# A change to a kernel

A Trainium2 kernel in raw Bass. Each change is traced through the code before it is run; then its result is given, and at the end why.

## The inputs

The reference program's inputs, by name, type and shape:

~~~text
x: float32 [2, 1024, 256]
ctx_1024: float32 [2, 77, 256]
L0_attn_Wq: float32 [256, 256]
L0_attn_bq: float32 [256]
L0_attn_Wk: float32 [256, 256]
L0_attn_bk: float32 [256]
L0_attn_Wv: float32 [256, 256]
L0_attn_bv: float32 [256]
L0_attn_q_scale: float32 [16]
L0_attn_q_bias: float32 [16]
L0_attn_k_scale: float32 [16]
L0_attn_k_bias: float32 [16]
L0_attn_v_scale: float32 [16]
L0_attn_v_bias: float32 [16]
L0_attn_Wo: float32 [256, 256]
L0_attn_bo: float32 [256]
L0_xattn_Wq: float32 [256, 256]
L0_xattn_bq: float32 [256]
L0_xattn_Wk: float32 [256, 256]
L0_xattn_bk: float32 [256]
L0_xattn_Wv: float32 [256, 256]
L0_xattn_bv: float32 [256]
L0_xattn_Wo: float32 [256, 256]
L0_xattn_bo: float32 [256]
L0_ffn_router_w: float32 [8, 256]
L0_ffn_router_b: float32 [8]
L0_ffn_expert_w: float32 [8, 256, 256]
L0_ffn_expert_b: float32 [8, 256]
L1_attn_qkv_w: float32 [256, 768]
L1_attn_qkv_b: float32 [768]
L1_attn_out_w: float32 [256, 256]
L1_attn_out_b: float32 [256]
L1_xattn_Wq: float32 [256, 256]
L1_xattn_bq: float32 [256]
L1_xattn_Wk: float32 [256, 256]
L1_xattn_bk: float32 [256]
L1_xattn_Wv: float32 [256, 256]
L1_xattn_bv: float32 [256]
L1_xattn_gamma: float32 [256]
L1_xattn_beta: float32 [256]
L1_ffn_Wr: float32 [256, 8]
L1_ffn_br: float32 [8]
L1_ffn_W1: float32 [8, 256, 1024]
L1_ffn_b1: float32 [8, 1024]
L1_ffn_W2: float32 [8, 1024, 256]
L1_ffn_b2: float32 [8, 256]
~~~

## The kernel

This version passes the check below. Parts that the changes do not touch are left out, as marked.

~~~python
from contextlib import ExitStack
import concourse.bass as bass
from concourse import mybir
F32 = mybir.dt.float32
BF16 = mybir.dt.bfloat16
I32 = mybir.dt.int32
U32 = mybir.dt.uint32
ALU = mybir.AluOpType
ACT = mybir.ActivationFunctionType
AX = mybir.AxisListType
P = 128
B, S, D = 2, 1024, 256
KD = D // P
NH, HD = 16, 16
T = B * S // P
TB = T // B
C = 77
E, F = 8, 1024
KF = F // P
BANK = 512
G = 4
NG = NH // G
NU = B * NG
# ... lines 24 to 27 left out
NSLOT = len(QUERY_PARTS)
KS = NSLOT * HD
KM = KS + 2
NST = 3
PR = 8
SCALE = HD ** -0.5
# ... lines 34 to 36 left out
NTB = 4
# ... lines 38 to 40 left out
class Region:
    def __init__(self, arena, size):
        self.arena, self.size, self.at = arena, size, 0
    def f32(self, n):
        a = self.at
        self.at += n
        assert self.at <= self.size, (self.at, self.size)
# ... lines 48 to 50 left out
def fills(causal):
    out = []
    for i in range(TB):
        keys = (i + 1) * P if causal else S
        for k in range(0, keys, BANK):
            out.append((i, k // BANK, min(BANK, keys - k)))
    return out
def build(nc, a, out):
    ctx = ExitStack()
    with ctx:
        sems = {}
        KEPT = ("const", "w_in", "xw_in", "kblk", "xv", "xs_clear", "x_in", "out", "e0_x")
        def sem(name):
            if name not in sems:
                sems[name] = nc.alloc_semaphore(name)
            return sems[name]
        SIZE = 53200
        arena = ctx.enter_context(nc.sbuf_tensor("arena", [P, SIZE], F32))
        PS = ctx.enter_context(nc.psum_tensor("banks", [P, 8, BANK], F32))
# ... lines 70 to 72 left out
        parts_dram = [scratch(f"parts{l}", [2, NPART, B * D, S], BF16) for l in range(2)]
        v_dram = [scratch(f"v{l}", [NU, P, TB, G * SLOT]) for l in range(2)]
# ... lines 75 to 79 left out
        hT = R.f32(KD * B * S).rearrange("p (k n) -> p k n", k=KD)
        ident = R.f32(P)
        identb = R.bf16(P)
# ... lines 83 to 85 left out
        future = R.bf16(P)
        futureT = R.bf16(P)
# ... lines 88 to 91 left out
        count = R.f32(32)
        order = R.f32(E)
        hmask = R.f32(8)
        base_mark = R.at
# ... lines 96 to 112 left out
        work_mark = R.at
        W0_IN, XW_IN, W_IN = 16 * 12, 16 * (8 + 2 * 5), 16 * 13
        CONST = 17
        def prepare(block):
            R.at = work_mark
# ... lines 118 to 129 left out
            def _(sp):
# ... lines 131 to 136 left out
                for i, n in enumerate(("Wq", "Wk", "Wv")):
                    load(w_qkv[0][:, 0:KD, i * D:(i + 1) * D], a[f"L0_attn_{n}"].rearrange("(k p) n -> p k n", p=P), "w0_in")
                for i, n in enumerate(("bq", "bk", "bv")):
                    load(w_qkv[0][:, 2, i * D:(i + 1) * D], a[f"L0_attn_{n}"].partition_broadcast(P), "w0_in")
                for i, n in enumerate("qkv"):
# ... lines 142 to 169 left out
            def _(pool):
# ... lines 171 to 178 left out
                pool.iota(count, pattern=[[1, 32]], base=0, channel_multiplier=0,
# ... lines 180 to 189 left out
                pool.affine_select(out=future, in_=tmp, compare_op=ALU.is_ge, fill=MASKED, base=0,
                                   pattern=[[-1, P]], channel_multiplier=1).then_inc(sem("const"), 1)
                pool.affine_select(out=futureT, in_=tmp, compare_op=ALU.is_ge, fill=MASKED, base=0,
# ... lines 193 to 196 left out
                pool.tensor_copy(identb, ident).then_inc(sem("const"), 1)
            @block.vector
            def _(dve):
                dve.wait_ge(sem("w0_in"), W0_IN)
                flat = w_qkv[0].rearrange("p k (h d) -> p (k h) d", d=HD)
                dve.tensor_reduce(cmean, flat, AX.X, ALU.add).then_inc(sem("centre"), 1)
# ... lines 203 to 208 left out
            def _(pe):
# ... lines 210 to 227 left out
                for l in range(2):
                    for half in range(KD):
                        if n >= 2:
                            pe.wait_ge(sem("kt"), n - 1)
# ... lines 232 to 247 left out
            def _(dve):
# ... lines 249 to 261 left out
                for l in range(2):
                    for half in range(KD):
# ... lines 264 to 266 left out
                        dve.tensor_scalar(kt_raw[:, 0, :], PS[:, 3 + n % 2, 0:B * C], xk_b[l][:, half:half + 1], None,
                                          ALU.add).then_inc(sem("kt"), 1)
                        dve.wait_ge(sem("kt"), n + 1)
# ... lines 270 to 364 left out
        def qkv0(block):
            s = "q0"
            R.at = work_mark
            parts = [R.bf16(NPART * 4 * S).rearrange("p (n c t) -> p n c t", n=NPART, c=4) for _ in range(B)]
# ... lines 369 to 371 left out
            ub = [R.f32(BANK) for _ in range(3)]
# ... lines 373 to 380 left out
            def _(pe):
                pe.wait_ge(sem("centre"), 3)
                for i in range(T + 4):
                    if i < T:
# ... lines 385 to 388 left out
                        for n0, nw in ((0, BANK), (BANK, 3 * D - BANK)):
                            for k in range(KD):
                                mm = pe.matmul(PS[:, b0 + n0 // BANK, 0:nw], hT[:, k, i * P:(i + 1) * P],
                                               w_qkv[0][:, k, n0:n0 + nw], start=(k == 0), stop=(k == KD - 1))
                        mm.then_inc(sem(s + "_ps"), 1)
                    if i >= 4:
                        t = i - 4
                        pe.wait_ge(sem(s + "_n"), t + 1)
# ... lines 397 to 402 left out
            def _(dve):
                dve.wait_ge(sem("centre"), 3)
                for i in range(T + 2):
# ... lines 406 to 413 left out
                    if 1 <= i <= T:
                        t = i - 1
                        dve.wait_ge(sem(s + "_sq"), t + 1)
                        dve.tensor_reduce(ss[t % 4], sq[t % 2].rearrange("p (h d) -> p h d", d=HD), AX.X,
# ... lines 418 to 434 left out
            def _(pool):
                for v in vt:
                    pool.memset(v[:, :, HD:SLOT], 1.0).then_inc(sem(s + "_vpad"), 1)
                def norm(t):
# ... lines 439 to 446 left out
                    pool.tensor_tensor(c3[:, 0:2], c3[:, 0:2], ln_bias[:, 0:2].unsqueeze(2).to_broadcast([P, 2, NH, HD]),
                                       ALU.add).then_inc(sem(s + "_n"), 1)
# ... lines 449 to 474 left out
        def qkv1(block):
            s = "q1"
            R.at = work_mark
            parts = [R.bf16(NPART * 4 * S).rearrange("p (n c t) -> p n c t", n=NPART, c=4) for _ in range(B)]
            u_bufs = [R.f32(BANK) for _ in range(3)]
            vt = [R.f32(NH * SLOT).rearrange("p (h s) -> p h s", h=NH) for _ in range(2)]
            def where(i):
                b, m, half = i // 8, (i % 8) // 2, i % 2
                return b, m, half
            def source(i):
                b, m, half = where(i)
                return PS[:, 4 + i % 2, :], b_qk1[:, m:m + 1], s + "_ps", i + 1
            def dest(i, n):
                b, m, half = where(i)
                return parts[b][:, n, m, half * BANK:(half + 1) * BANK]
            act_split, pool_split = split_chunks(s, parts, u_bufs, source, dest)
            @block.tensor
            def _(pe):
                pe.wait_ge(sem("w_in"), W_IN)
                pe.wait_ge(sem("ln3_hT"), T)
                for i in range(16):
                    b, m, half = where(i)
                    if i >= 2:
                        pe.wait_ge(sem(s + "_s1"), i - 1)
                    for k in range(KD):
                        mm = pe.matmul(PS[:, 4 + i % 2, :], w_qkv[1][:, k, m * P:(m + 1) * P],
                                       hT[:, k, b * S + half * BANK:b * S + (half + 1) * BANK],
                                       start=(k == 0), stop=(k == KD - 1))
                    mm.then_inc(sem(s + "_ps"), 1)
                    if i >= 2:
                        pe.wait_ge(sem(s + "_v"), i - 1)
                    for k in range(KD):
                        mm = pe.matmul(PS[:, i % 2, 0:D], hT[:, k, i * P:(i + 1) * P], w_qkv[1][:, k, 2 * D:3 * D],
                                       start=(k == 0), stop=(k == KD - 1))
                    mm.then_inc(sem(s + "_vps"), 1)
            @block.scalar
            def _(act):
                act.wait_ge(sem("w_in"), W_IN)
                for i in range(17):
                    act_split(act, i)
            @block.gpsimd
            def _(pool):
                pool.wait_ge(sem("e0_x"), T)
                for v in vt:
                    pool.memset(v[:, :, HD:SLOT], 1.0).then_inc(sem(s + "_vpad"), 1)
                for i in range(17):
                    pool_split(pool, i)
            @block.vector
            def _(dve):
                dve.wait_ge(sem("w_in"), W_IN)
                for t in range(T):
                    dve.wait_ge(sem(s + "_vps"), t + 1)
                    if t >= 2:
                        dve.wait_ge(sem(f"{s}_vst{t % 2}"), 16 * (t // 2))
                    else:
                        dve.wait_ge(sem(s + "_vpad"), 2)
                    dve.tensor_tensor(vt[t % 2][:, :, 0:HD], PS[:, t % 2, 0:D].rearrange("p (h d) -> p h d", d=HD),
                                      w_qkv[1][:, 2, 2 * D:3 * D].rearrange("p (h d) -> p h d", d=HD),
                                      ALU.add).then_inc(sem(s + "_v"), 1)
            @block.sync
            def _(sp):
                for t in range(T):
                    sp.wait_ge(sem(s + "_v"), t + 1)
                    b = t // TB
                    sp.dma_start(v_dram[1][b * NG:(b + 1) * NG, :, t % TB, :].rearrange("g p n -> p g n"),
                                 vt[t % 2].rearrange("p (g j) s -> p g (j s)", g=NG)).then_inc(sem(f"{s}_vst{t % 2}"), 16)
                for b in range(B):
                    store_parts(sp, s, 1, b, parts)
        def attention(block, l, causal):
            s, q = f"a{l}", f"q{l}"
            R.at = work_mark
            qst = [R.bf16(G * S).rearrange("p (j t) -> p j t", j=G) for _ in range(NST)]
            kst = [R.bf16(G * S).rearrange("p (j t) -> p j t", j=G) for _ in range(NST)]
            spare = hT.rearrange("p k n -> p (k n)")
            VW = TB * G * SLOT
            vst = [spare[:, r * VW:(r + 1) * VW].rearrange("p (t j s) -> p t j s", t=TB, j=G) for r in range(NST)]
            prob = [R.f32(S) for _ in range(PR)]
            osb = spare[:, NST * VW:NST * VW + S]
            m2 = R.f32(G * TB * 2).rearrange("p (j t a) -> p j t a", j=G, a=2)
            mx = R.f32(G * TB).rearrange("p (j t) -> p j t", j=G)
            mh = R.bf16(2 * G * TB)
            mhl = mh.rearrange("p (c j t) -> p c j t", c=2, j=G)
            mT = R.bf16(P)
            rs = R.f32(TB * G).rearrange("p (t j) -> p t j", t=TB)
# ... lines 559 to 573 stand in the diff
            def _(sp):
                def load(u):
                    r = u % NST
                    if u >= NST:
                        sp.wait_ge(sem(s + "_pv"), (u - NST + 1) * TB)
                    for slot in range(NSLOT):
                        for st, qk, part in ((qst, 0, QUERY_PARTS[slot]), (kst, 1, KEY_PARTS[slot])):
                            sp.dma_start(st[r][slot * HD:(slot + 1) * HD],
                                         parts_dram[l][qk, part].rearrange("(u j d) t -> u d j t", j=G, d=HD)[u]
                                         ).then_inc(sem(f"{s}_in{r}"), 16)
                    sp.dma_start(vst[r].rearrange("p t j s -> p (t j s)"),
                                 v_dram[l].rearrange("u p t n -> u p (t n)")[u]).then_inc(sem(f"{s}_in{r}"), 16)
                sp.wait_ge(sem(q + "_parts"), PARTS_ST)
                for r in range(2):
                    sp.wait_ge(sem(f"{q}_vst{r}"), 16 * T // 2)
                for u in range(NST):
                    load(u)
                sp.wait_ge(sem(s + "_ones"), NST)
                for u in range(NU):
                    sp.wait_ge(sem(s + "_mT"), u + 1)
                    sp.dma_start(qst[u % NST][KS:KM], mT[0:2 * G * TB]).then_inc(sem(s + "_rows"), 16)
                    if 1 <= u <= NU - NST:
# ... lines 596 to 702 stand in the diff
                    act.copy(osb, opsum).then_inc(sem(s + "_o"), 1)
                unit(0, first=True)
                with act.Fori(1, NU) as u:
                    unit(u)
                copy_out(NU - 1)
            @block.vector
            def _(dve):
# ... lines 710 to 716 stand in the diff
                    dve.wait_ge(sem(s + "_mx"), u + 1)
                    dve.tensor_scalar(mhl[:, 0], mx, -1.0, None, ALU.mult).then_inc(sem(s + "_mhi"), 1)
# ... lines 719 to 730 stand in the diff
                    dve.reciprocal(rs, o[:, :, :, HD]).then_inc(sem(s + "_rs"), 1)
                    dve.wait_ge(sem(s + "_rs"), u + 1)
                    PW = TB * P
                    dst = ctx[:, pair * PW:(pair + 1) * PW] if isinstance(pair, int) else ctx[:, bass.ds(pair * PW, PW)]
                    dst = dst.rearrange("p (t a j d) -> p t a j d", t=TB, a=2, j=G)[:, :, half]
                    dve.tensor_tensor(dst, o[:, :, :, 0:HD],
                                      rs.unsqueeze(3).to_broadcast([P, TB, G, HD]), ALU.mult).then_inc(sem(s + "_n"), 1)
                dve.wait_ge(sem(q + "_parts"), PARTS_ST)
                for r in range(2):
                    dve.wait_ge(sem(f"{q}_vst{r}"), 16 * T // 2)
                for r in range(NST):
                    dve.memset(kst[r][KS:KM].rearrange("p j t -> p (j t)"), 1.0).then_inc(sem(s + "_ones"), 1)
                dve.memset(m2.rearrange("p j t a -> p (j t a)"), LOWEST).then_inc(sem(s + "_m2"), 1)
                dve.wait_ge(sem(s + "_m2"), 1)
                dve.nop().then_inc(sem(s + "_n"), 1)
                for f in range(NF):
                    reduce(0, f)
                maxima(0, first=True)
                for f in range(AHEAD):
                    reduce(1, f)
                def unit(u, pair=None, half=None, before_last=False):
                    for f in range(AHEAD, NF):
                        reduce(u + 1, f)
                        if f == OUT_FILL and pair is not None:
                            normalize(u - 1, pair, half)
                    maxima(u + 1)
                    if not before_last:
                        for f in range(AHEAD):
                            reduce(u + 2, f)
                unit(0)
                with dve.Fori(0, NU // 2 - 2) as i:
                    unit(i * 2 + 1, i, 0)
                    unit(i * 2 + 2, i, 1)
                unit(NU - 3, NU // 2 - 2, 0)
                unit(NU - 2, NU // 2 - 2, 1, before_last=True)
                normalize(NU - 2, NU // 2 - 1, 0)
                normalize(NU - 1, NU // 2 - 1, 1)
        def project(block, l):
            s, at, lns = f"p{l}", f"a{l}", ("ln0", "ln3")[l]
            R.at = work_mark
            ct = [R.f32(KD * P).rearrange("p (k n) -> p k n", k=KD) for _ in range(2)]
            blocks = ctx.rearrange("p (b k t n) -> p b k t n", b=B, k=KD, t=TB)
            @block.tensor
            def _(pe):
                pe.wait_ge(sem("w_in"), W_IN)
                pe.wait_ge(sem(at + "_n"), NU + 1)
                def turn(t):
                    if t >= 2:
                        pe.wait_ge(sem(s + "_ct"), t - 1)
                    for k in range(KD):
                        mm = pe.transpose(PS[:, t % 2, k * P:(k + 1) * P], blocks[:, t // TB, k, t % TB, :], ident)
                    mm.then_inc(sem(s + "_ctp"), 1)
                turn(0)
                for t in range(T):
                    if t + 1 < T:
                        turn(t + 1)
                    pe.wait_ge(sem(s + "_ct"), t + 1)
                    if t >= 2:
                        pe.wait_ge(sem(s + "_x"), t - 1)
                    for k in range(KD):
                        mm = pe.matmul(PS[:, 2 + t % 2, 0:D], ct[t % 2][:, k, :], w_out[l][:, k, :],
                                       start=(k == 0), stop=(k == KD - 1))
                    mm.then_inc(sem(s + "_y"), 1)
            @block.scalar
            def _(act):
                for t in range(T):
                    act.wait_ge(sem(s + "_ctp"), t + 1)
                    if t >= 2:
                        act.wait_ge(sem(s + "_y"), t - 1)
                    act.copy(ct[t % 2], PS[:, t % 2, 0:D].rearrange("p (k n) -> p k n", k=KD)).then_inc(sem(s + "_ct"), 1)
            @block.vector
            def _(dve):
                dve.wait_ge(sem(lns + "_xb"), 1)
                for t in range(T):
                    dve.wait_ge(sem(s + "_y"), t + 1)
                    dve.tensor_tensor(x[:, t, :], x[:, t, :], PS[:, 2 + t % 2, 0:D], ALU.add).then_inc(sem(s + "_x"), 1)
        def cross(block, l, top):
            s, lns = f"x{l}", ("ln1", "ln4")[l]
            R.at = work_mark
            cell = R.f32(2 * 10).rearrange("p (r n) -> p r n", r=2)
# ... lines 811 to 827 left out
            def late(v):
                return not isinstance(v, int) or v > 0
            def inside(t):
                return not isinstance(t, int) or 0 <= t < T
            def each(body):
# ... lines 833 to 842 left out
            def _(pe):
# ... lines 844 to 856 left out
                def scores(t, r, b):
# ... lines 858 to 860 left out
                    for h0, hn, bank, col in GROUPS:
                        kb = kblk[l][:, b, h0 // 8, h0 % 8:h0 % 8 + hn, :]
                        mm = pe.matmul(PS[:, bank, col:col + hn * C], qt[r][:, h0 // 8, :],
                                       kb.rearrange("p j c -> p (j c)"), start=True, stop=True)
# ... lines 865 to 873 left out
                def context(t, r, b):
# ... lines 875 to 877 left out
                    for g in range(NG):
                        for j in range(G):
                            mm = pe.matmul(PS[SLOT * j:SLOT * (j + 1), OB, g * P:(g + 1) * P], xv[l][0:C, b, g * G + j, :],
                                           wT[r][0:C, g * G + j, :], start=True, stop=True)
                    mm.then_inc(sem(s + "_op"), 1)
                def turn_context(t, r):
                    pe.wait_ge(sem(s + "_ot"), t + 1)
                    if late(t):
                        pe.wait_ge(sem(s + "_n"), t)
# ... lines 887 to 889 left out
                def output(t, r):
                    pe.wait_ge(sem(s + "_n"), t + 1)
# ... lines 892 to 920 left out
            def _(act):
# ... lines 922 to 932 left out
                def body(act, t, r):
                    o = 1 - r
                    if top and inside(t - 1):
                        act.wait_ge(sem(s + "_d2"), t)
                        act.activation(left[o], left[o], ACT.Exp, scale=SCALE).then_inc(sem(s + "_e2"), 1)
# ... lines 938 to 942 left out
                    if top and inside(t + 1):
# ... lines 944 to 947 left out
                        for c0, bank, nb, w in OUTS:
                            act.copy(sc[o].rearrange("p h c -> p (h c)")[:, c0:c0 + nb * w].rearrange("p (a n) -> p a n", a=nb),
                                     PS[:, bank:bank + nb, 0:w]).then_inc(sem(s + "_scout"), 1)
# ... lines 951 to 953 left out
                    if inside(t):
                        act.wait_ge(sem(s + "_d"), t + 1)
                        act.activation(ex[r], ex[r], ACT.Exp, scale=SCALE if top else 1.0).then_inc(sem(s + "_e"), 1)
# ... lines 957 to 966 left out
                each(body)(act)
            @block.gpsimd
            def _(pool):
# ... lines 970 to 984 left out
                each(body)(pool)
            @block.vector
            def _(dve):
# ... lines 988 to 1011 left out
                def maxima(t, r):
# ... lines 1013 to 1015 left out
                    for c0, bank, nb, w in OUTS:
                        dve.tensor_scalar(sc[r].rearrange("p h c -> p (h c)")[:, c0:c0 + nb * w].rearrange("p (a n) -> p a n", a=nb),
                                          PS[:, bank:bank + nb, 0:w], -3.4028234e38, None, ALU.max).then_inc(sem(s + "_scout"), 1)
                    dve.wait_ge(sem(s + "_scout"), t * 2 + 2)
                    dve.tensor_reduce(m8[r][:, 0, :, 0], sc[r], AX.X, ALU.max).then_inc(sem(s + "_m"), 1)
                def normalize(t, r):
# ... lines 1022 to 1032 left out
                    dve.tensor_tensor(cx[r].rearrange("p (h d) -> p h d", h=NH), o[:, :, 0:HD],
                                      rs[r].unsqueeze(2).to_broadcast([P, NH, HD]), ALU.mult).then_inc(sem(s + "_n"), 1)
                def body(dve, t, r):
# ... lines 1036 to 1046 left out
                    if l == 0 and inside(t - 3):
                        dve.wait_ge(sem(s + "_y"), t - 2)
                        row = x[:, t - 3, :] if isinstance(t, int) else x[:, bass.ds(t - 3, 1), :].rearrange("p a d -> p (a d)")
                        dve.tensor_tensor(row, row, PS[:, QB, D:2 * D], ALU.add).then_inc(sem(s + "_xd"), 1)
                each(body)(dve)
            if l == 1:
                @block.sync
                def _(sp):
                    def store(t, r):
                        sp.wait_ge(sem(s + "_n"), t + 1)
# ... lines 1057 to 1101 left out
        def moe(block, l, free_sem, free_val):
            s, lns = f"e{l}", ("ln2", "ln5")[l]
            big = l == 1
            R.at = base_mark if big else work_mark
# ... lines 1106 to 1113 left out
            c1, c2, c3 = R.f32(E), R.f32(E), R.f32(E)
# ... lines 1115 to 1144 left out
            bias_rows = [scratch(f"bias{l}{i}", [NPART, n], BF16) for i, (_, _, _, _, n) in enumerate(bias_names)]
# ... lines 1146 to 1208 left out
            def _(act):
                act.wait_ge(sem(s + "_ld"), 1)
                act.activation(tb, ta, ACT.Exp).then_inc(sem(s + "_le"), 1)
            @block.vector
            def _(dve):
# ... lines 1214 to 1234 left out
                link(dve.tensor_reduce(m1, lg, AX.X, ALU.max))
# ... lines 1236 to 1239 left out
                link(dve.tensor_reduce(posf, lg, AX.X, ALU.max))
# ... lines 1241 to 1243 left out
                link(dve.tensor_reduce(m1, tb, AX.X, ALU.add))
# ... lines 1245 to 1249 left out
                while d < T:
# ... lines 1251 to 1256 left out
                link(dve.tensor_scalar(c1, total, 1.0 / P, None, ALU.mult))
                link(dve.tensor_tensor(cmp1[:, 0:E, :], c1.unsqueeze(2).to_broadcast([P, E, T]),
                                       count[:, 0:T].unsqueeze(1).to_broadcast([P, E, T]), ALU.is_gt))
                link(dve.tensor_reduce(nt, cmp1[:, 0:E, :], AX.X, ALU.add))
                a0, a1 = nt, c2
                d = 1
                while d < E:
# ... lines 1264 to 1269 left out
                link(dve.tensor_tensor(c1, ends, nt, ALU.subtract))
                link(dve.tensor_scalar(c1, c1, float(P), None, ALU.mult))
                link(dve.tensor_tensor(lg, cur, tot, ALU.subtract))
                link(dve.tensor_tensor(lg, lg, c1.unsqueeze(1).to_broadcast(te), ALU.add))
                link(dve.tensor_tensor(lg, lg, PS[:, 6, 0:T * E].rearrange("p (t e) -> p t e", t=T), ALU.add))
                link(dve.tensor_tensor(lg, lg, oh, ALU.mult))
                link(dve.tensor_reduce(posf, lg, AX.X, ALU.add))
                dve.tensor_copy(posi, posf).then_inc(sem(s + "_pos"), 1)
                ee = cmp1.rearrange("p e j -> p (e j)")[:, 0:24 * E].rearrange("p (s e) -> p s e", s=24)
                link(dve.tensor_tensor(ee, ends.unsqueeze(1).to_broadcast([P, 24, E]),
                                       count[:, 0:24].unsqueeze(2).to_broadcast([P, 24, E]), ALU.is_le))
                link(dve.tensor_reduce(eidf, ee, AX.X, ALU.add))
# ... lines 1282 to 1284 left out
            def _(pool):
# ... lines 1286 to 1288 left out
                for t in range(T):
                    pool.indirect_dma_start(
                        out=xs_dram[l], out_offset=bass.IndirectOffsetOnAxis(ap=posi[:, t:t + 1], axis=0),
                        in_=h[:, t, :], in_offset=None).then_inc(sem(s + "_sc"), 16)
# ... lines 1293 to 1303 left out
            def late(v):
                return not isinstance(v, int) or v > 0
            def inside(t):
                return not isinstance(t, int) or 0 <= t < NS
            def each(eng, body):
# ... lines 1309 to 1317 left out
            def expert(t):
                return eid[0:1, t:t + 1] if isinstance(t, int) else eid[0:1, bass.ds(t, 1)]
            @block.sync
            def _(sp):
                sp.wait_ge(sem(s + "_sc"), 16 * T)
# ... lines 1323 to 1329 left out
                AHEAD = NTB + 1
                for t in range(AHEAD):
                    load(t, t % NTB)
                for t in range(NTB):
                    load(t + AHEAD, (t + AHEAD) % NTB)
                    store(t, t)
                with sp.Fori(1, (NS - AHEAD) // NTB) as i:
                    for r in range(NTB):
                        load(i * NTB + r + AHEAD, (r + AHEAD) % NTB)
                        store(i * NTB + r, r)
                for t in range((NS - AHEAD) // NTB * NTB, NS):
                    if t + AHEAD < NS:
                        load(t + AHEAD, (t + AHEAD) % NTB)
                    store(t, t % NTB)
            @block.tensor
            def _(pe):
# ... lines 1346 to 1358 left out
                def hidden(t, r):
# ... lines 1360 to 1363 left out
                    for half in range(2):
                        ps = PS[:, 2 + half, :]
                        for k in range(KD):
                            pe.matmul(ps, xsT[r][:, k, :], W1[:, bass.ds(e * (KD * F) + k * F + half * BANK, BANK)],
                                      start=(k == 0), stop=False)
                        mm = pe.matmul(ps, onesb[0:NPART, :], b1[:, bass.ds(e * F + half * BANK, BANK)], start=False, stop=True)
# ... lines 1370 to 1400 left out
                each(pe, step)
            @block.scalar
            def _(act):
# ... lines 1404 to 1420 left out
                each(act, step)
            @block.vector
            def _(dve):
# ... lines 1424 to 1434 left out
                each(dve, step)
# ... lines 1436 to 1439 left out
        with nc.Block() as block:
# ... lines 1441 to 1444 left out
            attention(block, 0, causal=False)
# ... lines 1446 to 1453 left out
        with nc.Block() as block:
# ... lines 1455 to 1457 left out
            attention(block, 1, causal=True)
# ... lines 1459 to 1469 left out
def kernel(**inputs):
# ... lines 1471 to 1476 left out
    for name, value in inputs.items():
# ... lines 1478 to 1480 left out
    out = nc.dram_tensor("decoded", (B, S, D), F32, kind="ExternalOutput").ap()
# ... lines 1482 to 1484 left out
~~~

## The check

Each version is built for the chip and then run in the instruction-level simulator with its race detector on. The run must end, and the outputs must be finite and agree with the reference within bounds. A version can fail by a data race, a semaphore race, a deadlock, NaN or inf, wrong values, a read of memory that it has not written, or a refusal by the build. The simulator fills memory that was never written with NaN and refuses most reads of bytes that still belong to an earlier tile.

## Change 1, to the kernel above

~~~diff
--- before.py
+++ after.py
@@ -559,15 +559,22 @@
             head_fills = fills(causal)
             unit_fills = [(j, *f) for j in range(G) for f in head_fills]
             NF = len(unit_fills)
-            RING = NF + 2
-            STEPS = G * TB
+            NBK = 3
+            RING = -(-(NF + 1) // NBK) * NBK
             AHEAD = NF // 4
-            assert RING % 2 == 0
-            score = [PS[:, 2:4, :].rearrange("p a n -> p (a n)"), PS[:, 4:6, :].rearrange("p a n -> p (a n)")]
+            items = []
+            for kt in range(TB):
+                lo = kt * P if causal else 0
+                for j in range(G):
+                    for c0 in range(0, S, BANK):
+                        if c0 + BANK > lo:
+                            items.append((kt, j, max(lo, c0), c0 + BANK))
+            NI = len(items)
+            SRING = -(-NI // NBK) * NBK
+            upto_kt = [sum(1 for it in items if it[0] <= kt) for kt in range(TB)]
+            PVW = 4 * BANK
+            WORK = sum(c1 - c0 for _, _, c0, c1 in items) + BANK + 2 * (TB - 1) * PVW
             opsum = PS[:, 6:8, :].rearrange("p a n -> p (a n)")
-            cost = [(TB - st // G if causal else TB) for st in range(STEPS)]
-            done = [sum(cost[:st]) / sum(cost) for st in range(STEPS + 1)]
-            OUT_STEP = 2
             OUT_FILL = AHEAD + NF // 8
             IN = 16 * (2 * NSLOT + 1)
             @block.sync
@@ -596,107 +603,116 @@
                         load(u - 1 + NST)
             @block.tensor
             def _(pe):
-                def pass1(u, r, f):
-                    if not (isinstance(u, int) and u * RING + f < 2):
-                        pe.wait_ge(sem(s + "_red"), u * RING + f - 1)
+                def count(u, each, more=0):
+                    return u[0] * (NST * each) + (u[1] * each + more)
+                def after(u, k):
+                    return u[0], u[1] + k
+                def pass1(u, f):
+                    r = u[1] % NST
+                    if not (isinstance(u[0], int) and u[0] == 0 and u[1] == 0 and f < NBK):
+                        pe.wait_ge(sem(s + "_red"), count(u, RING, f - NBK + 1))
                     if f < NF:
                         j, i, kb, w = unit_fills[f]
                         diag = causal and kb == i * P // BANK
-                        mm = pe.matmul(PS[:, f % 2, 0:w], qst[r][0:KS, j, i * P:(i + 1) * P],
+                        mm = pe.matmul(PS[:, f % NBK, 0:w], qst[r][0:KS, j, i * P:(i + 1) * P],
                                        kst[r][0:KS, j, kb * BANK:kb * BANK + w], start=True, stop=not diag)
                         if diag:
-                            mm = pe.matmul(PS[:, f % 2, w - P:w], identb, future, start=False, stop=True)
+                            mm = pe.matmul(PS[:, f % NBK, w - P:w], identb, future, start=False, stop=True)
                         mm.then_inc(sem(s + "_fill"), 1)
                     else:
-                        pe.wait_ge(sem(s + "_mh"), u + 1)
-                        pe.transpose(PS[0:2 * G * TB, 0, 0:P // 2].bitcast(BF16), mh, identb).then_inc(sem(s + "_fill"), 2)
-                def pass2(u, r, st, bank):
-                    kt, j = st // G, st % G
+                        pe.wait_ge(sem(s + "_mh"), count(u, 1, 1))
+                        pe.transpose(PS[0:2 * G * TB, f % NBK, 0:P // 2].bitcast(BF16), mh, identb
+                                     ).then_inc(sem(s + "_fill"), RING - NF)
+                def pass2(u, n):
+                    r = u[1] % NST
+                    kt, j, c0, c1 = items[n]
+                    pe.wait_ge(sem(s + "_exp"), count(u, SRING, n + 1))
+                    diag = causal and c0 == kt * P
+                    bank = PS[:, NBK + n % NBK, 0:c1 - c0]
+                    mm = pe.matmul(bank, kst[r][0:KM, j, kt * P:(kt + 1) * P], qst[r][0:KM, j, c0:c1],
+                                   start=True, stop=not diag)
+                    if diag:
+                        mm = pe.matmul(bank[:, 0:P], identb, futureT, start=False, stop=True)
+                    mm.then_inc(sem(s + "_sc"), 1)
+                def pv(u, kt, bank):
+                    r = u[1] % NST
                     lo = kt * P if causal else 0
                     c0, c1 = max(lo, bank * BANK), (bank + 1) * BANK
-                    first = c0 == lo
-                    if c0 >= c1:
-                        return
-                    if first:
-                        pe.wait_ge(sem(s + "_exp"), u * STEPS + st + 1)
-                    diag = causal and first
-                    mm = pe.matmul(score[st % 2][:, c0:c1], kst[r][0:KM, j, kt * P:(kt + 1) * P],
-                                   qst[r][0:KM, j, c0:c1], start=True, stop=not diag)
-                    if diag:
-                        mm = pe.matmul(score[st % 2][:, lo:lo + P], identb, futureT, start=False, stop=True)
-                    if bank == 1:
-                        mm.then_inc(sem(s + "_sc"), 1)
-                def pv(u, r, kt):
-                    pe.wait_ge(sem(s + "_exp"), u * STEPS + (kt + 1) * G + 2)
-                    if kt == 0:
-                        pe.wait_ge(sem(s + "_n"), u + 1)
-                    lo = kt * P if causal else 0
-                    for bank in range(2):
-                        c0, c1 = max(lo, bank * BANK), (bank + 1) * BANK
-                        if c0 >= c1:
-                            continue
+                    if c0 < c1:
+                        pe.wait_ge(sem(s + "_exp"), count(u, SRING, upto_kt[kt] + NBK))
+                        if kt == 0 and bank == 0:
+                            pe.wait_ge(sem(s + "_n"), count(u, 1, 1))
                         lastk = TB - 1 if not causal or bank == 1 else BANK // P - 1
                         for j in range(G):
                             mm = pe.matmul(opsum[SLOT * j:SLOT * (j + 1), c0:c1], vst[r][:, kt, j, :],
                                            prob[(kt * G + j) % PR][:, c0:c1], start=(kt == 0), stop=(kt == lastk))
-                    mm.then_inc(sem(s + "_pv"), 1)
+                        if bank == 1:
+                            mm.then_inc(sem(s + "_pv"), 1)
                 def turn_output(u):
-                    pe.wait_ge(sem(s + "_o"), u + 2)
+                    pe.wait_ge(sem(s + "_o"), count(u, 1, 2))
                     for t in range(TB):
                         mm = pe.transpose(opsum[:, t * P:(t + 1) * P], osb[:, t * P:(t + 1) * P], ident)
                     mm.then_inc(sem(s + "_ot"), 1)
                 pe.wait_ge(sem("const"), CONST)
                 pe.wait_ge(sem(s + "_in0"), IN)
                 for f in range(NF + 1):
-                    pass1(0, 0, f)
+                    pass1((0, 0), f)
                 pe.wait_ge(sem(s + "_in1"), IN)
                 for f in range(AHEAD):
-                    pass1(1, 1, f)
-                def unit(u, r, n1=None, n2=None):
-                    r1, r2 = (r + 1) % NST, (r + 2) % NST
-                    pe.wait_ge(sem(s + "_rows"), (u + 1) * 16)
+                    pass1((0, 1), f)
+                def unit(u, n1=None, n2=None):
+                    r2 = (u[1] + 2) % NST
+                    pe.wait_ge(sem(s + "_rows"), count(u, 16, 16))
                     queue = []
                     if n1 is not None:
-                        queue += [(u + 1, r1, f) for f in range(AHEAD, NF + 1)]
+                        queue += [(after(u, 1), f) for f in range(AHEAD, NF + 1)]
                     if n2 is not None:
                         pe.wait_ge(sem(f"{s}_in{r2}"), n2)
-                        queue += [(u + 2, r2, f) for f in range(AHEAD)]
-                    at = 0
-                    for st in range(STEPS):
-                        for bank in range(2):
-                            upto = round(len(queue) * (done[st] + (done[st + 1] - done[st]) * (bank + 1) / 2))
-                            while at < upto:
-                                pass1(*queue[at])
-                                at += 1
-                            pass2(u, r, st, bank)
-                        if st == OUT_STEP:
-                            turn_output(u - 1)
-                        if st % G == 1 and st > G:
-                            pv(u, r, st // G - 1)
-                    pv(u, r, TB - 1)
+                        queue += [(after(u, 2), f) for f in range(AHEAD)]
+                    at, past = 0, 0
+                    def first_pass(columns):
+                        nonlocal at, past
+                        while at < min(1, (past + columns / 2) / WORK) * len(queue):
+                            pass1(*queue[at])
+                            at += 1
+                        past += columns
+                    for n, (kt, j, c0, c1) in enumerate(items):
+                        first_pass(c1 - c0)
+                        pass2(u, n)
+                        begun = n + 1 - (upto_kt[kt - 1] if kt else 0)
+                        size = upto_kt[kt] - n - 1 + begun
+                        if kt == 0 and begun == size // 2:
+                            first_pass(BANK)
+                            turn_output(after(u, -1))
+                        if kt and begun in (size // 2, size):
+                            first_pass(PVW)
+                            pv(u, kt - 1, begun // size)
+                    first_pass(2 * WORK)
+                    pv(u, TB - 1, 0)
+                    pv(u, TB - 1, 1)
                 with pe.Fori(0, 2) as i:
                     for r in range(NST):
-                        unit(i * NST + r, r, IN, (i + 1 + (r + 2) // NST) * IN)
-                unit(6, 0, IN)
-                unit(7, 1)
-                turn_output(NU - 1)
+                        unit((i, r), IN, (i + 1 + (r + 2) // NST) * IN)
+                unit((2, 0), IN)
+                unit((2, 1))
+                turn_output((2, 1))
             @block.scalar
             def _(act):
-                act.nop().then_inc(sem(s + "_exp"), 2)
+                act.nop().then_inc(sem(s + "_exp"), NBK)
                 def unit(u, first=False):
-                    for st in range(STEPS):
-                        kt = st // G
-                        act.wait_ge(sem(s + "_sc"), u * STEPS + st + 1)
+                    for n, (kt, j, c0, c1) in enumerate(items):
+                        act.wait_ge(sem(s + "_sc"), u * NI + n + 1)
                         if not (first and kt < 2):
                             act.wait_ge(sem(s + "_pv"), u * TB + kt - 1)
-                        lo = kt * P if causal else 0
-                        act.activation(prob[st % PR][:, lo:S], score[st % 2][:, lo:S], ACT.Exp,
+                        act.activation(prob[(kt * G + j) % PR][:, c0:c1], PS[:, NBK + n % NBK, 0:c1 - c0], ACT.Exp,
                                        scale=SCALE).then_inc(sem(s + "_exp"), 1)
-                        if st == 0:
+                        if n == 1:
                             if first:
                                 act.nop().then_inc(sem(s + "_o"), 1)
                             else:
                                 copy_out(u - 1)
+                    if SRING > NI:
+                        act.nop().then_inc(sem(s + "_exp"), SRING - NI)
                 def copy_out(u):
                     act.wait_ge(sem(s + "_pv"), (u + 1) * TB)
                     act.wait_ge(sem(s + "_ot"), u + 1)
@@ -710,7 +726,7 @@
                 def reduce(u, f):
                     j, i, kb, w = unit_fills[f]
                     dve.wait_ge(sem(s + "_fill"), u * RING + f + 1)
-                    dve.tensor_reduce(m2[:, j, i, kb:kb + 1], PS[:, f % 2, 0:w], AX.X, ALU.max).then_inc(sem(s + "_red"), 1)
+                    dve.tensor_reduce(m2[:, j, i, kb:kb + 1], PS[:, f % NBK, 0:w], AX.X, ALU.max).then_inc(sem(s + "_red"), 1)
                 def maxima(u, first=False):
                     dve.wait_ge(sem(s + "_red"), u * RING + NF)
                     dve.tensor_tensor(mx, m2[:, :, :, 0], m2[:, :, :, 1], ALU.max).then_inc(sem(s + "_mx"), 1)
@@ -719,12 +735,12 @@
                     dve.wait_ge(sem(s + "_mhi"), u + 1)
                     dve.scalar_tensor_tensor(out=mhl[:, 1], in0=mx, scalar=-1.0, in1=mhl[:, 0], op0=ALU.mult,
                                              op1=ALU.subtract).then_inc(sem(s + "_mh"), 1)
-                    dve.wait_ge(sem(s + "_fill"), u * RING + NF + 2)
+                    dve.wait_ge(sem(s + "_fill"), (u + 1) * RING)
                     if not first:
                         dve.wait_ge(sem(s + "_rows"), 16 * u)
-                    dve.tensor_copy(mT[0:2 * G * TB], PS[0:2 * G * TB, 0, 0:P // 2].bitcast(BF16)).then_inc(sem(s + "_mT"), 1)
+                    dve.tensor_copy(mT[0:2 * G * TB], PS[0:2 * G * TB, NF % NBK, 0:P // 2].bitcast(BF16)).then_inc(sem(s + "_mT"), 1)
                     dve.wait_ge(sem(s + "_mT"), u + 1)
-                    dve.nop().then_inc(sem(s + "_red"), 2)
+                    dve.nop().then_inc(sem(s + "_red"), RING - NF)
                 def normalize(u, pair, half):
                     o = opsum.rearrange("p (t j s) -> p t j s", t=TB, j=G)
                     dve.wait_ge(sem(s + "_ot"), u + 2)
~~~

### Trace

1. Hunks in order.
 - Constants: `NBK = 3`, `RING` rounded up to a multiple of 3, a new `items` list (key tile, head, column half), `SRING`, `upto_kt`, `PVW`, `WORK`. `score`, `cost`, `done`, `STEPS` and `OUT_STEP` go.
 - Tensor block: `pass1` on banks 0 to 2, `pass2` on banks 3 to 5, `pv` split per output bank, units written as pairs `(i, r)`, first-pass fills paced by `first_pass`.
 - Scalar block: one activation per item, initial `_exp` increment of 3, and a new `act.nop()` of `SRING - NI` per unit.
 - Vector block: bank `f % NBK`, the transpose copied from bank `NF % NBK`, a closing nop of `RING - NF`.

2. Numbers. TB = 8, G = 4, NU = 8, P = 128, BANK = 512. Layer 0 (not causal): 16 fills per head, NF = 64, RING = 66, AHEAD = 16, `OUT_FILL` = 16 + 8 = 24. There are 64 items, SRING = 66, `upto_kt` = 8, 16, ... 64. Layer 1: NF = 48, RING = 51, AHEAD = 12, NI = SRING = 48.

3. Do banks 0 to 2 recycle correctly? `pass1` waits `_red >= u*RING + f - 2`, which is the reduce of fill f-3 on the same bank. Layer 0's transpose is f = 64 on bank 1, waiting for 62 reduces (fill 61, bank 1). For the next unit, f = 0 waits u*66+64, which is fill 63 of bank 0 reduced. Its f = 1 waits u*66+65, reachable only after the closing nop. That nop follows `dve.wait_ge(sem(s + "_mT"), u + 1)`, so the copy out of bank 1 is complete. In layer 1 the transpose is on bank 0; next f = 0 waits u*51+49, which also needs the nop. `_fill` rises by 2 or 3 at the transpose, matching `(u + 1) * RING`. Closed.

4. Does `count` reproduce the old indices? For `(i, r)` it gives i*3*each + r*each + more. `after(u, -1)` at `(0, 0)` gives `_o >= 1`, met by `act.nop().then_inc(sem(s + "_o"), 1)` at n = 1. `(2, 0)` is unit 6 and `(2, 1)` is unit 7. Slot `u[1] % NST` is right for r+1 and r+2. Closed.

5. Banks 3 to 5. `pass2` waits `_exp >= u*66 + n + 1`; after item m completes the value is 3 + u*66 + m + 1, so m = n - 3, on the same bank. Each item fits one bank (width at most 512). Across units, n = 0 waits u*66+67, meaning all 64 activations if the nop's 2 comes after them.

6. Is that so? After the last activation, `act.nop().then_inc(sem(s + "_exp"), SRING - NI)` stands with no wait before it. The Trainium skill (PSUM) says a nop is executed on the sequencer, and its increment can fire while earlier engine work is in flight. Then u*66+67 may be reached with only 62 activations done. `pv(u, 7)` waits that same value, 64 + 3, so it could read `prob` entries still being written. This is a possible race in layer 0, from unit 0 on. In layer 1 SRING = NI, so no such nop exists. The finding stays open as schedule-dependent.

7. `prob` reuse. Activations of kt wait `_pv >= u*8 + kt - 1`, so `pv(u, kt-2)` is complete; the buffer index has period 8 = two key tiles. `_pv` is incremented only with bank 1, which is present for every kt (lo at most 896). Closed.

8. Could the PE wait on `_n` close a cycle? `pv(u, 0, 0)` waits `_n >= u + 1`. `_n` starts at 1 by the Vector nop and each `normalize` adds 1, so `normalize(u - 1)` must be complete. On the Vector queue that call comes inside `unit(u)` after `reduce(u + 1, f)` with f == OUT_FILL = 24. So fill (u+1, 24) must be issued by PE before `pv(u, 0, 0)`. Fills of u+1 start in unit u at f = 16, so nine queue entries must have been issued by then.

9. Position of `pv(u, 0, 0)` in layer 0: kt = 1, size 8, begun = 4, hence n = 11. WORK = 64*512 + 512 + 2*7*2048 = 32768 + 512 + 28672 = 61952. Before it, `past` = 12*512 + 512 (the turn_output call at n = 3) = 6656. Then `first_pass(PVW)` runs with (6656 + 1024) / 61952 = 0.12397.

10. Units 0 to 5: the queue is 49 entries (f = 16 to 64) plus 16 of u+2, 65 in all. 0.12397 * 65 = 8.06, so the loop `while at < ...` stops at 9. Entries 0 to 8 are f = 16 to 24. Fill 24 is issued, just in time. `turn_output(u - 1)` was issued at n = 3, so `normalize(u - 1)`'s `_ot >= u + 1` is met. These units proceed.

11. Unit 6: `unit((2, 0), IN)` gives n1 = IN and n2 None, so the queue is 49 entries. 0.12397 * 49 = 6.07, so the loop stops at 7. Entries 0 to 6 are f = 16 to 22. Fills 23 and 24 of unit 7 are still behind `pv(u, kt - 1, begun // size)` in PE program order. The earlier calls issue fewer: at n = 11 before `pass2`, 6400/61952*49 = 5.06, at = 6.

12. What PE waits for there: `count((2, 0), 1, 1)` = 7. What Vector has supplied: 1 from the nop plus `normalize(0)` to `normalize(4)`, that is 6. `normalize(5)` is in `unit(NU - 2, NU // 2 - 2, 1, before_last=True)`, after `reduce(7, 24)`. Vector first reaches `reduce(7, 23)`, waiting `_fill >= 7*66 + 24`; PE has supplied 7*66 + 23, as f = 22 was last.

13. Could anything else raise either semaphore? `_n` has no other increment in this block beyond the nop and `normalize`; `_fill` comes only from `pass1` on PE. PE is held at the wait and issues its instructions in order. Scalar cannot help: it produces only `_exp` and `_o`. So PE waits for Vector and Vector for PE, in unit 6 of layer 0, on every schedule.

14. Cross-check against the removed pacing: with 32 equal steps, after step 5 it had `round(49 * 6 / 32)` = 9 entries, f = 16 to 24, so unit 6 got through. The removed pacing met exactly the need; the new weighting, with PV work included in WORK, misses it by two fills when the queue shrinks to 49.

15. Weighing. The cycle of steps 11 to 13 is certain and needs no particular timing. The unguarded Scalar nop of step 6 is met earlier in time, but depends on how its increment falls against the last activation. The forecast is a hang in the seventh unit of the first attention, with a semaphore race as the second candidate.

Verdict before the run: it deadlocks (chance of passing: 3 in 100).

### Result

The version failed with a semaphore race.

~~~text
SemaphoreRace: PE (I-2151) waits for semaphore $159 a0_exp >= 67, which can be met by Activation (I-3883) (incremented it to 65), Activation (I-3886) (incremented it to 66), Activation (I-3889) (incremented it to 67) and also by Activation (I-3883) (incremented it to 65), Activation (I-3890) (incremented it to 69): on hardware the wait may pass after either.
~~~

## Trying a fix

Step 6 found it: I-3890 is the unguarded nop adding `SRING - NI` = 2, the 69; I-3883 to I-3889 are the last activations, and PE's 67 is `pv(0, 7)`. Moving the 2 onto the last activation orders it. Steps 9 to 13's later deadlock is mended by lowering `OUT_FILL`.

~~~diff
--- before.py
+++ after.py
@@ -576,5 +576,5 @@
             WORK = sum(c1 - c0 for _, _, c0, c1 in items) + BANK + 2 * (TB - 1) * PVW
             opsum = PS[:, 6:8, :].rearrange("p a n -> p (a n)")
-            OUT_FILL = AHEAD + NF // 8
+            OUT_FILL = AHEAD + NF // 16
             IN = 16 * (2 * NSLOT + 1)
             @block.sync
@@ -706,5 +706,5 @@
                             act.wait_ge(sem(s + "_pv"), u * TB + kt - 1)
                         act.activation(prob[(kt * G + j) % PR][:, c0:c1], PS[:, NBK + n % NBK, 0:c1 - c0], ACT.Exp,
-                                       scale=SCALE).then_inc(sem(s + "_exp"), 1)
+                                       scale=SCALE).then_inc(sem(s + "_exp"), SRING - NI + 1 if n == NI - 1 else 1)
                         if n == 1:
                             if first:
@@ -712,6 +712,4 @@
                             else:
                                 copy_out(u - 1)
-                    if SRING > NI:
-                        act.nop().then_inc(sem(s + "_exp"), SRING - NI)
                 def copy_out(u):
                     act.wait_ge(sem(s + "_pv"), (u + 1) * TB)
~~~

The last activation raises `_exp` from 66 to 69 on completion, so 67 now implies all 64. In unit 6, layer 0 has issued seven queue entries before `pv` waits and normalisation at fill 20 needs five; layer 1 has six and needs four at fill 15. The earlier normalisation still follows `turn_output`, issued after three entries at most. The main risks are an increment of 3 on an activation and a further hidden race. Chance of passing: 85 in 100.

The patched version passed the check.

The pass confirms that putting the 2 on the last activation closes the `_exp` race; the patched version was not run on a chip. It cures the fault, adds no wait and keeps the whole change. `OUT_FILL` was not tested alone. By count it also mends layer 1, where unit 6 issued f = 12 to 17 against fill 18. Its price is that four fills' reductions in layer 0, three in layer 1, now follow `normalize`.

## Why change 1 failed

The deciding rule is on the Trainium skill's PSUM page: a nop's increment waits only for earlier instructions to be dispatched, not completed. Before the change no nop closed a unit on Scalar: `_exp` rose by `STEPS` activations, and its one nop stood before them all.

A chip could be harmed (not run): `pv` could read columns of `prob` that items 62 and 63 have yet to write.

The trace in hindsight. Step 6 found the fault with the right numbers. It then left the finding "open as schedule-dependent", which the check does not require, and step 15 went wrong by ranking it second because it "depends on how its increment falls against the last activation". A semaphore race needs no unlucky timing: two sets of increments that can meet one wait suffice. The wait stands in unit 0, six units before the hang.

The hang of steps 8 to 13 survives a recount, though no run shows it. The patched version does not have it: `AHEAD + NF // 16` gives 20 in layer 0, while `WORK` stays 61952 and f = 16 to 22 are issued, so fill 20 is there in time.

To carry over. When a counter is padded by an increment on a nop, check each wait that does not count it. Where the increment could meet such a wait in place of an unfinished instruction, it must be ordered after that wait, or after the completion of the instructions whose increments the wait counts. A wait in front of the nop can give that order, and so can moving the increment onto the last of those instructions. If it can meet a wait in place of an unfinished instruction, rank that race by where the wait stands, ahead of any later certain hang.
